# A change to a kernel

A Trainium2 kernel in raw Bass. Each change is traced through the code before it is run; then its result is given, and at the end why.

## The inputs

From the reference program:

~~~python
kernel_name = 'mk_gps_d1_gnn_r8_4760b7'
~~~

The reference program's inputs, by name, type and shape:

~~~text
x: float32 [6250, 256]
src: int32 [206250]
dst: int32 [206250]
L0_gnn_W: float32 [256, 256]
L0_gnn_b: float32 [256]
L0_gnn_a_src: float32 [4, 64]
L0_gnn_a_dst: float32 [4, 64]
L0_mix_Wqkv: float32 [768, 256]
L0_mix_ln1_g: float32 [256]
L0_mix_ln1_b: float32 [256]
L0_mix_W1: float32 [256, 256]
L0_mix_b1: float32 [256]
L0_mix_W2: float32 [256, 256]
L0_mix_b2: float32 [256]
L0_mix_ln2_g: float32 [256]
L0_mix_ln2_b: float32 [256]
L0_ffn_sW1: float32 [256, 256]
L0_ffn_sb1: float32 [256]
L0_ffn_sW2: float32 [256, 128]
L0_ffn_sb2: float32 [128]
L0_ffn_sW3: float32 [128, 256]
L0_ffn_sb3: float32 [256]
L0_ffn_eW1: float32 [4, 256, 128]
L0_ffn_eb1: float32 [4, 128]
L0_ffn_eW2: float32 [4, 128, 64]
L0_ffn_eb2: float32 [4, 64]
L0_ffn_eW3: float32 [4, 64, 256]
L0_ffn_eb3: float32 [4, 256]
L0_ffn_gW: float32 [256, 4]
L0_ffn_gb: float32 [4]
~~~

## The kernel

This version passes the check below. Parts that the changes do not touch are left out, as marked.

~~~python
import numpy as np
import concourse.bass as bass
from concourse import mybir
from contextlib import ExitStack
F32, BF16, I32, U16 = mybir.dt.float32, mybir.dt.bfloat16, mybir.dt.int32, mybir.dt.uint16
ALU = mybir.AluOpType
ACT = mybir.ActivationFunctionType
AX = mybir.AxisListType
ds = bass.ds
P = 128
N, C, H = 6250, 256, 4
HD = C // H
E_ALL = 206250
NB = -(-N // P)
TAIL = N - (NB - 1) * P
BATCH = 4
NBP = -(-NB // BATCH) * BATCH
ITERS = NBP // BATCH
TAIL_BATCH, LAST_BATCH = ITERS - 1, ITERS - 2
W4 = BATCH * P
NBK = NB + 1
TE = -(-E_ALL // P)
TE_LAST = E_ALL - (P - 1) * TE
SUB = 31
SUBS = (16, 15)
FIRST_UNITS, PART_UNITS = 2, 10
PARTS = (TE // SUB - FIRST_UNITS) // PART_UNITS
PART = PART_UNITS * SUB
G = 2
GR = G * P
GROUPS = 4
LOTS = 6
IT_MAX = -(-((E_ALL + NB * (GR - 1)) // GR) // (LOTS * GROUPS)) + 2 * ITERS
NG = (IT_MAX * LOTS + 4) * GROUPS
BLK_COLS = -(-NG // P)
LIST = (NG + 1) * GR
TB = C + H
NO_NODE = 200.0
NO_TARGET = NBP * P
TINY_SUM, BOUND_GAP, LOWER_BY, MAX_SWEEPS = 1e-20, 46.0, 40.0, 16000
EPS_LN, EPS_ATTN, SLOPE = 1e-5, 1e-6, 0.2
MH, MD = 8, 32
KVC = 132
SH1, SH2, EH1, EH2, NE = 256, 128, 128, 64, 4
BUCKETS_A_TURN = 10
assert NB - (ITERS - 1) * BATCH == 1
assert NBP - NB >= 2
assert TE == (FIRST_UNITS + PARTS * PART_UNITS) * SUB and sum(SUBS) == SUB
assert NBK % BUCKETS_A_TURN == 0 and NB <= NBK < P
def wait_freed(engine, semaphore, count):
    if not (isinstance(count, int) and count == 0):
        engine.wait_ge(semaphore, count)
def first_and_rest(engine, count, body):
    body(0)
    with engine.Fori(1, count) as it:
        body(it)
def stage_sort_and_mix(nc, A, sh):
    ctx = ExitStack()
    with ctx:
        sb = lambda name, shape, dt=F32: ctx.enter_context(nc.sbuf_tensor(name, shape, dt))
        sem = lambda name: ctx.enter_context(nc.semaphore(name))
        x = sb("x_all", [P, NBP, C])
        xn = sb("xn_all", [P, NBP, C])
        ident, iota_row, ones_row = sh["ident"], sh["iota_row"], sh["ones_row"]
        node_col = sh["node_col"]
        banks = [ctx.enter_context(nc.psum_tensor(f"bank1_{i}", [P, 512], F32)) for i in range(8)]
        pos = sb("pos", [P, TE], I32)
        payload = sb("payload", [P, TE, 2], I32)
        spare = xn[:, :, :].rearrange("p b c -> p (b c)")
        at = [0]
        def carve(words):
            at[0] += words
            return spare[:, at[0] - words:at[0]]
        src_i = carve(TE).bitcast(I32)
        dst_i = carve(TE).bitcast(I32)
        int_tmp = carve(TE).bitcast(I32)
        bucket = carve(TE // 2).bitcast(BF16)
        hit = [carve(TE // 2).bitcast(BF16) for i in range(2)]
        running = [carve(PART).bitcast(I32) for i in range(2)]
        places = carve(PART).bitcast(I32)
        pad_rows = carve(2 * (LIST // (2 * P))).rearrange("p (r w) -> p r w", w=2)
        grp_cmp = carve(BLK_COLS * (NB - 1))
        assert at[0] <= NBP * C
        counts = sb("counts", [P, NBK])
        totals = sb("totals", [P, NBK])
        grp_i = sb("grp_i", [P, NBK], I32)
        grp_end = sb("grp_end", [P, NBK])
        base = sb("base", [P, NBK])
        carry = sb("carry", [P, NBK])
        grp_no = sb("grp_no", [P, BLK_COLS])
        grp_blk = sb("grp_blk", [P, BLK_COLS])
        grp_blk_i = sb("grp_blk_i", [P, BLK_COLS], I32)
        it_cmp = sb("it_cmp", [P, ITERS, IT_MAX])
        it_end = sb("it_end", [P, ITERS + 1])
        it_least = sb("it_least", [P, ITERS])
        before = sb("before", [P, P])
        ones_sq = sb("ones_sq", [P, P])
        stage_pos = [sb(f"stage_pos{i}", [P, SUBS[i]], I32) for i in range(2)]
        stage_pay = [sb(f"stage_pay{i}", [P, SUBS[i], 2], I32) for i in range(2)]
        NW = 3 * C + 3 * C
        w_nat = sb("w_nat", [P, NW // P, C])
        wT = sb("wT", [P, 2, NW])
# ... lines 103 to 128 left out
        x1 = sb("x1", [P, BATCH, C])
        (s_pads_set, s_src, s_dst, s_x, s_w, s_misc, s_fill, s_filled, s_const) = map(sem, (
            "s_pads_set", "s_src", "s_dst", "s_x", "s_w", "s_misc", "s_fill", "s_filled", "s_const"))
        (s_counts, s_base, s_pos, s_staged0, s_staged1, s_scat0, s_scat1, s_blk, s_blkd, s_blkr) = map(sem, (
            "s_counts", "s_base", "s_pos", "s_staged0", "s_staged1", "s_scat0", "s_scat1", "s_blk", "s_blkd", "s_blkr"))
        (s_wtr, s_wtc, s_gw, s_gwc, s_kv0) = map(sem, ("s_wtr", "s_wtc", "s_gw", "s_gwc", "s_kv0"))
        (s_var, s_std, s_xn, s_tr, s_xT, s_g, s_wh, s_tab, s_kv, s_kmin, s_kexp, s_vc, s_kk, s_acc, s_nd) = map(sem, (
            "s_var", "s_std", "s_xn", "s_tr", "s_xT", "s_g", "s_wh", "s_tab", "s_kv", "s_kmin", "s_kexp", "s_vc",
# ... lines 137 to 139 left out
                            "s_x1", "s_tr3", "s_xT3", "s_h", "s_h1", "s_y2", "s_y2r"))
        s_dve, s_pool, s_xc, s_mixed, s_mout, s_zero_row = map(sem, (
            "s_dve", "s_pool", "s_xc", "s_mixed", "s_mout", "s_zero_row"))
        s_staged, s_scat = (s_staged0, s_staged1), (s_scat0, s_scat1)
        block = ctx.enter_context(nc.Block())
        @block.sync
        def _(sp):
            sp.wait_ge(s_pads_set, 4)
            for dst, src, s in ((src_i, A["src"], s_src), (dst_i, A["dst"], s_dst)):
                sp.dma_start(dst[0:P - 1, :], src[0:(P - 1) * TE].rearrange("(p t) -> p t", t=TE)).then_inc(s, 16)
                sp.dma_start(dst[P - 1:P, 0:TE_LAST],
                             src[(P - 1) * TE:E_ALL].rearrange("(p t) -> p t", p=1)).then_inc(s, 16)
            sp.dma_start(w_nat[:, 0:6, :], A["L0_mix_Wqkv"].rearrange("(a p) c -> p a c", p=P)).then_inc(s_w, 16)
            for i, name in enumerate(("L0_gnn_W", "L0_mix_W1", "L0_mix_W2")):
                sp.dma_start(w_nat[:, 6 + 2 * i:8 + 2 * i, :],
                             A[name].rearrange("(a p) c -> p a c", p=P)).then_inc(s_w, 16)
            for i, name in enumerate(("L0_gnn_a_dst", "L0_gnn_a_src")):
                for h in range(H):
                    sp.dma_start(a_mat[HD * (h % 2):HD * (h % 2) + HD, h // 2, H * i + h:H * i + h + 1],
                                 A[name][h, :].rearrange("(d a) -> d a", a=1)).then_inc(s_misc, 16)
            sp.dma_start(b_row[:, 0:C], A["L0_gnn_b"].rearrange("(a c) -> a c", a=1)).then_inc(s_misc, 16)
            sp.dma_start(b2_row[:, :], A["L0_mix_b2"].rearrange("(a c) -> a c", a=1)).then_inc(s_misc, 16)
            for dst, name in ((b_col, "L0_gnn_b"), (b1_col, "L0_mix_b1")):
                for a in range(2):
                    sp.dma_start(dst[:, a:a + 1],
                                 A[name][a * P:(a + 1) * P].rearrange("(p a) -> p a", a=1)).then_inc(s_misc, 16)
            for i, name in enumerate(("ln1_g", "ln1_b", "ln2_g", "ln2_b")):
                sp.dma_start(ln[:, i, :], A["L0_mix_" + name].partition_broadcast(P)).then_inc(s_misc, 16)
            sp.dma_start(x[:, 0:NB - 1, :],
                         A["x"][0:(NB - 1) * P, :].rearrange("(b p) c -> p b c", p=P)).then_inc(s_x, 16)
            sp.dma_start(x[0:TAIL, NB - 1, :], A["x"][(NB - 1) * P:N, :]).then_inc(s_x, 16)
            sp.dma_start(sh["table"][NO_TARGET:NO_TARGET + 1, :],
                         x[0:1, NB:NB + 2, :].rearrange("p b c -> p (b c)")[:, 0:TB]).then_inc(s_zero_row, 16)
            sp.wait_ge(s_fill, 2)
            for half in range(2):
                sp.dma_start(sh["list"][half * (LIST // 2):(half + 1) * (LIST // 2), :]
                             .rearrange("(p r) w -> p r w", p=P), pad_rows.bitcast(I32)).then_inc(s_filled, 16)
            def columns(it):
                first = 0
                for half, n in enumerate(SUBS):
                    wait_freed(sp, s_scat[half], it * (16 * n))
                    sp.dma_start(stage_pos[half][:, :], pos[:, ds(it * SUB + first, n)]).then_inc(s_staged[half], 16)
                    sp.dma_start(stage_pay[half][:, :, :], payload[:, ds(it * SUB + first, n), :])\
                        .then_inc(s_staged[half], 16)
                    first += n
            sp.wait_ge(s_pos, 1)
            first_and_rest(sp, FIRST_UNITS, columns)
            sp.wait_ge(s_blk, 1)
            sp.dma_start(sh["blk_dram"].rearrange("(p r) -> p r", r=BLK_COLS), grp_blk_i[:, :]).then_inc(s_blkd, 16)
            sp.wait_ge(s_blkd, 16)
            sp.dma_start(sh["blk"][0:1, :], sh["blk_dram"].rearrange("(a g) -> a g", a=1)).then_inc(s_blkr, 16)
            sp.wait_ge(s_blkr, 16)
            sp.wait_ge(s_zero_row, 16)
            for part in range(PARTS):
                sp.wait_ge(s_pos, part + 2)
                first = FIRST_UNITS + part * PART_UNITS
                with sp.Fori(first, first + PART_UNITS) as it:
                    columns(it)
        @block.gpsimd
        def _(pool):
            g = nc.gpsimd
            done = [0]
            def step(ins):
                done[0] += 1
                ins.then_inc(s_pool, 1)
                pool.wait_ge(s_pool, done[0])
            step(g.memset(ident[:, :], 0.0))
            step(g.affine_select(out=ident[:, :], in_=ident[:, :], compare_op=ALU.not_equal, fill=1.0, base=0,
                                 pattern=[[-1, P]], channel_multiplier=1))
            step(g.memset(ones_sq[:, :], 1.0))
            step(g.affine_select(out=before[:, :], in_=ones_sq[:, :], compare_op=ALU.is_gt, fill=0.0, base=0,
                                 pattern=[[1, P]], channel_multiplier=-1))
            step(g.iota(iota_row[:, :], [[1, P]], base=0, channel_multiplier=0, allow_small_or_imprecise_dtypes=True))
            step(g.iota(node_col[:, :], [[1, 1]], base=0, channel_multiplier=1, allow_small_or_imprecise_dtypes=True))
            step(g.iota(grp_no[:, :], [[1, BLK_COLS]], base=0, channel_multiplier=BLK_COLS,
                        allow_small_or_imprecise_dtypes=True))
            step(g.affine_select(out=tail_rows[:, :], in_=ones_sq[:, 0:1], compare_op=ALU.is_gt, fill=0.0, base=TAIL,
                                 pattern=[[0, 1]], channel_multiplier=-1))
            g.memset(ones_row[:, :], 1.0).then_inc(s_const, 1)
            g.memset(pad_rows[:, :, 0].bitcast(I32), NO_TARGET).then_inc(s_fill, 1)
            g.memset(pad_rows[:, :, 1], NO_NODE).then_inc(s_fill, 1)
            due = [pool.alloc_register(f"due_staged{half}") for half in range(2)]
            for half in range(2):
                pool.reg_mov(due[half], 32)
            pool.wait_ge(s_filled, 32)
            with pool.Fori(0, TE // SUB) as it:
                for half, n in enumerate(SUBS):
                    pool.wait_ge(s_staged[half], due[half])
                    pool.reg_add(due[half], due[half], 32)
                    for t in range(n):
                        g.indirect_dma_start(sh["list"], bass.IndirectOffsetOnAxis(ap=stage_pos[half][:, t:t + 1], axis=0),
                                             stage_pay[half][:, t, :], None).then_inc(s_scat[half], 16)
            for half, n in enumerate(SUBS):
                pool.wait_ge(s_scat[half], 16 * n * (TE // SUB))
        @block.vector
        def _(dve):
            v = nc.vector
            done = [0]
            def step(ins):
                done[0] += 1
                ins.then_inc(s_dve, 1)
                dve.wait_ge(s_dve, done[0])
            last_t = slice(TE_LAST, TE)
            v.memset(src_i[96:P, last_t], NB * P).then_inc(s_pads_set, 1)
            v.memset(dst_i[96:P, last_t], 0).then_inc(s_pads_set, 1)
            v.memset(a_mat[:, :, :], 0.0).then_inc(s_pads_set, 1)
            v.memset(x[:, NB - 1:NBP, :], 0.0).then_inc(s_pads_set, 1)
            dve.wait_ge(s_src, 32)
            step(v.tensor_scalar(int_tmp, src_i, 7, None, ALU.logical_shift_right))
            step(v.tensor_copy(bucket, int_tmp))
            dve.wait_ge(s_const, 1)
            with dve.Fori(0, NBK // BUCKETS_A_TURN) as turn:
                for i in range(BUCKETS_A_TURN):
                    b = turn * BUCKETS_A_TURN + i
                    if i >= 2:
                        dve.wait_ge(s_counts, b - 1)
                    v.tensor_scalar(hit[i % 2], bucket, iota_row[:, ds(b, 1)], 0.0, ALU.is_equal, ALU.add,
                                    accum_out=counts[:, ds(b, 1)]).then_inc(s_counts, 1)
                dve.wait_ge(s_counts, (turn + 1) * BUCKETS_A_TURN)
            step(v.tensor_scalar(int_tmp, src_i, P - 1, None, ALU.bitwise_and))
            step(v.tensor_copy(payload[:, :, 1].bitcast(F32), int_tmp))
            dve.wait_ge(s_dst, 32)
            step(v.tensor_copy(payload[:, :, 0], dst_i))
            dve.wait_ge(s_base, 1)
            step(v.tensor_scalar(totals[:, :], banks[7][:, 0:NBK], float(GR - 1), None, ALU.add))
            step(v.tensor_copy(grp_i[:, :], totals[:, :]))
            step(v.tensor_scalar(grp_i[:, :], grp_i[:, :], GR.bit_length() - 1, None, ALU.logical_shift_right))
            step(v.tensor_copy(totals[:, :], grp_i[:, :]))
            step(v.tensor_tensor_scan(grp_end[:, :], totals[:, :], totals[:, :], 0.0, ALU.add, ALU.bypass))
            step(v.tensor_copy(tail_groups[:, :], totals[:, NB - 1:NB]))
            step(v.tensor_scalar(grp_end[:, 0:NB - 1], grp_end[:, 0:NB - 1], tail_groups[:, 0:1], None, ALU.add))
            step(v.tensor_copy(grp_end[:, NB - 1:NB], tail_groups[:, :]))
            step(v.tensor_tensor(totals[:, :], grp_end[:, :], totals[:, :], ALU.subtract))
            step(v.memset(totals[:, NB:NBK], float(NG)))
            step(v.scalar_tensor_tensor(base[:, :], totals[:, :], float(GR), banks[7][:, 64:64 + NBK], ALU.mult, ALU.add))
            step(v.tensor_scalar(carry[:, :], base[:, :], -1.0, None, ALU.add))
            def part_places(first, width, number):
                def counted(ins):
                    done[0] += 1
                    ins.then_inc(s_dve, 1)
                with dve.Fori(0, NBK // BUCKETS_A_TURN) as turn:
                    done[0] = 0
                    dve.sem_clear(s_dve)
                    for pair in range(BUCKETS_A_TURN // 2):
                        buckets = [turn * BUCKETS_A_TURN + 2 * pair + i for i in range(2)]
                        so_far = 8 * pair
                        for i, b in enumerate(buckets):
                            if pair:
                                dve.wait_ge(s_dve, so_far - (0 if i else 3))
                            counted(v.tensor_scalar(hit[i][:, 0:width], bucket[:, ds(first, width)],
                                                    iota_row[:, ds(b, 1)], None, ALU.is_equal))
                        for i, b in enumerate(buckets):
                            dve.wait_ge(s_dve, so_far + 1 + i)
                            counted(v.tensor_tensor_scan(running[i][:, 0:width], hit[i][:, 0:width],
                                                         hit[i][:, 0:width], carry[:, ds(b, 1)],
                                                         ALU.add, ALU.bypass))
                        dve.wait_ge(s_dve, so_far + 3)
                        counted(v.copy_predicated(places[:, 0:width], hit[0][:, 0:width].bitcast(U16),
                                                  running[0][:, 0:width]))
                        counted(v.tensor_copy(carry[:, ds(buckets[0], 1)], running[0][:, width - 1:width]))
                        dve.wait_ge(s_dve, so_far + 4)
                        counted(v.tensor_copy(carry[:, ds(buckets[1], 1)], running[1][:, width - 1:width]))
                        dve.wait_ge(s_dve, so_far + 5)
                        counted(v.copy_predicated(places[:, 0:width], hit[1][:, 0:width].bitcast(U16),
                                                  running[1][:, 0:width]))
                    dve.wait_ge(s_dve, done[0])
                v.tensor_copy(pos[:, ds(first, width)], places[:, 0:width]).then_inc(s_pos, 1)
                dve.wait_ge(s_pos, number)
            part_places(0, FIRST_UNITS * SUB, 1)
            done[0] = 0
            dve.sem_clear(s_dve)
            ge = grp_cmp.rearrange("p (r b) -> p r b", b=NB - 1)
            step(v.tensor_tensor(ge, grp_no[:, :].unsqueeze(2).broadcast_to([P, BLK_COLS, NB - 1]),
                                 grp_end[:, 0:NB - 1].unsqueeze(1).broadcast_to([P, BLK_COLS, NB - 1]), ALU.is_ge))
# ... lines 314 to 316 left out
            step(v.tensor_tensor(grp_blk[:, :], grp_blk[:, :], grp_no[:, :], ALU.add))
            v.tensor_copy(grp_blk_i[:, :], grp_blk[:, :]).then_inc(s_blk, 1)
            for k in range(ITERS):
                last_block = BATCH * k - 1 if k else NB - 1
# ... lines 321 to 327 left out
            step(v.tensor_tensor_scan(it_cmp[:, :, 0], it_least[:, :], it_end[:, 1:ITERS + 1], 0.0, ALU.add, ALU.max))
            step(v.tensor_copy(it_end[:, 1:ITERS + 1], it_cmp[:, :, 0]))
            step(v.tensor_copy(sh["bounds"][:, :], it_end[0:1, :]))
            with dve.Fori(0, PARTS) as part:
                part_places(part * PART + FIRST_UNITS * SUB, PART, part + 2)
            done[0] = 0
            dve.sem_clear(s_dve)
            done[0] = 0
            dve.sem_clear(s_dve)
            step(v.memset(valid[:, :], 1.0))
# ... lines 338 to 342 left out
            dve.wait_ge(s_x, 32)
            dve.wait_ge(s_filled, 32)
            def one_turn(it):
                done[0] = 0
                dve.sem_clear(s_dve)
                for u in range(BATCH):
                    v.bn_stats(stats[:, u, :], x[:, ds(it * BATCH + u, 1), :].rearrange("p a c -> p (a c)"))\
                        .then_inc(s_dve, 1)
                done[0] += BATCH
                dve.wait_ge(s_dve, done[0])
                for u in range(BATCH):
                    v.bn_aggr(mv[:, u, :], stats[:, u, :]).then_inc(s_dve, 1)
                done[0] += BATCH
                dve.wait_ge(s_dve, done[0])
                v.tensor_scalar(inv[:, :], mv[:, :, 1], EPS_LN, None, ALU.add).then_inc(s_var, 1)
                dve.wait_ge(s_std, it + 1)
# ... lines 359 to 444 left out
        def _(act):
# ... lines 446 to 481 left out
            def one_turn(it):
                act.wait_ge(s_tr2, it + 1)
                for k in range(2):
                    last = s.copy(xT[:, k, :], banks[k][:, :])
                last.then_inc(s_xT2, 1)
                for m in range(2):
                    act.wait_ge(s_qmin, it * 2 + m + 1)
                    s.activation(q_min[:, m, :], q_min[:, m, :], ACT.Exp).then_inc(s_qexp, 1)
                act.wait_ge(s_var2, it * 2 + 1)
                s.activation(std[:, :], inv[:, :], ACT.Sqrt).then_inc(s_std2, 1)
                act.wait_ge(s_tr3, it + 1)
                for k in range(2):
                    last = s.copy(xT[:, k, :], banks[k][:, :])
                last.then_inc(s_xT3, 1)
                for m in range(2):
                    act.wait_ge(s_h, it * 2 + m + 1)
                    s.activation(qT[:, m, :], banks[2 + m][:, :], ACT.Gelu, bias=b1_col[:, m:m + 1]).then_inc(s_h1, 1)
                act.wait_ge(s_var2, it * 2 + 2)
                s.activation(std[:, :], inv[:, :], ACT.Sqrt).then_inc(s_std2, 1)
                if not isinstance(it, int):
                    mixed_out(it - 1)
# ... lines 503 to 508 left out
            mixed_out(ITERS - 1)
            act.wait_ge(s_mout, 16 * ITERS)
            act.wait_ge(s_tab, 16 * ITERS)
        @block.tensor
        def _(pe):
# ... lines 514 to 527 left out
            for o in range(2):
                last = t.matmul(banks[6][0:1, 16:24], b_col[:, o:o + 1], a_mat[:, o, :], start=o == 0, stop=o == 1)
            last.then_inc(s_gw, 1)
            pe.wait_ge(s_counts, NBK)
            t.matmul(banks[7][:, 0:NBK], ones_sq[:, :], counts[:, :], start=True, stop=True)
            t.matmul(banks[7][:, 64:64 + NBK], before[:, :], counts[:, :], start=True, stop=True).then_inc(s_base, 1)
            pe.wait_ge(s_gwc, 1)
            pe.wait_ge(s_kv0, 1)
            def one_turn(it):
# ... lines 537 to 542 left out
                for u in range(BATCH):
                    n = it * BATCH + u
                    wait_freed(pe, s_wh, it * BATCH + max(u - 1, 0))
                    for k in range(2):
                        t.matmul(banks[2 + u % 2][:, 0:C + 2 * H], xT[:, k, P * u:P * u + P], g_w[:, k, :],
                                 start=k == 0, stop=False)
                    t.matmul(banks[2 + u % 2][:, 0:C + 2 * H], ones_row[:, :], b_row[:, :], start=False, stop=True)\
                        .then_inc(s_g, 1)
                    wait_freed(pe, s_kk, it * BATCH + max(u - 1, 0))
                    wait_freed(pe, s_vc, it * BATCH + max(u - 1, 0))
                    for k in range(2):
                        last = t.matmul(banks[4 + u % 2][:, :], xT[:, k, P * u:P * u + P], wT[:, k, C:3 * C],
# ... lines 555 to 602 left out
def stage_edges_and_feed_forward(nc, A, sh):
    TILES = GROUPS * G
    QUAD = 4
    ctx = ExitStack()
    with ctx:
        sb = lambda name, shape, dt=F32: ctx.enter_context(nc.sbuf_tensor(name, shape, dt))
        sem = lambda name: ctx.enter_context(nc.semaphore(name))
        sems = lambda name, n: [sem(f"{name}{i}") for i in range(n)]
        banks = [ctx.enter_context(nc.psum_tensor(f"bank2_{i}", [P, 512], F32)) for i in range(8)]
        t8, ad, blk, bounds = sh["t8"], sh["ad"], sh["blk"], sh["bounds"]
        iota_row, node_col, ident = sh["iota_row"], sh["node_col"], sh["ident"]
# ... lines 614 to 644 left out
        s_dve = sem("s_dve2")
# ... lines 646 to 659 left out
        top = sb("top", [P, BATCH])
        gate = sb("gate", [P, BATCH, NE])
        gate_e = sb("gate_e", [P, BATCH, NE])
        cmp = sb("cmp", [P, BATCH, NE, NE])
        cmp2 = sb("cmp2", [P, BATCH, NE, NE])
        wgt = sb("wgt", [P, BATCH, NE])
        wT = sb("wT3", [NE + 1, W4])
        h2, he1, he2 = sb("h2", [P, W4]), sb("he1", [P, NE, W4]), sb("he2", [P, 2, W4])
# ... lines 668 to 678 left out
        def is_tail(batch):
            return isinstance(batch, int) and batch == TAIL_BATCH
# ... lines 681 to 781 left out
        def _(pool):
            g = nc.gpsimd
            pool.wait_ge(s_max, 2)
            g.partition_all_reduce(ad_top[:, :], ad_max[:, :], P, sh["RMAX"]).then_inc(s_top, 1)
            due = [pool.alloc_register(f"due_col{l}") for l in range(LOTS)]
            for l in range(LOTS):
                pool.reg_mov(due[l], 16)
            def gathers(it, l):
                wait_freed(pool, s_mul[l], it * GROUPS)
                pool.wait_ge(s_col[l], due[l])
                pool.reg_add(due[l], due[l], 16)
                for t in range(TILES):
                    g.indirect_dma_start(
                        gathered[:, l, t, :], None, sh["table"],
                        bass.IndirectOffsetOnAxis(ap=col[l][:, t // G, t % G, 0:1], axis=0)).then_inc(s_gath[l], 16)
            def sweep_gathers(group):
                take(pool, w_col, 16)
                for k in range(G):
                    g.indirect_dma_start(
                        sweep_rows[:, k, :], None, sh["table"],
                        bass.IndirectOffsetOnAxis(ap=sweep_col[:, k, 0:1], axis=0)).then_inc(w_rows, 16)
            gathers(0, 0)
            pool.wait_ge(s_plan, 1)
            collect(pool, sweep_gathers)
            for l in range(1, LOTS):
                gathers(0, l)
            g.memset(expert_rows[:, :], 1.0).then_inc(s_pool, 1)
            pool.wait_ge(s_pool, 1)
            g.affine_select(out=expert_rows[:, :], in_=expert_rows[:, :], compare_op=ALU.is_ge, fill=0.0, base=0,
                            pattern=[[1, NE * EH2]], channel_multiplier=-EH2).then_inc(s_pool, 1)
            pool.wait_ge(s_pool, 2)
            g.affine_select(out=expert_rows[:, :], in_=expert_rows[:, :], compare_op=ALU.is_gt, fill=0.0, base=EH2,
                            pattern=[[-1, NE * EH2]], channel_multiplier=EH2).then_inc(s_set, 1)
            g.memset(lower[:, :, :], 1.0).then_inc(s_pool, 1)
            pool.wait_ge(s_pool, 3)
            g.affine_select(out=lower[:, :, :], in_=lower[:, :, :], compare_op=ALU.is_gt, fill=0.0, base=0,
                            pattern=[[1, NE], [-1, NE]], channel_multiplier=0).then_inc(s_set, 1)
            end = pool.value_load(bounds[0:1, ITERS:ITERS + 1], min_val=2, max_val=IT_MAX - 1)
            with pool.Fori(1, end) as it:
                for l in range(LOTS):
                    gathers(it, l)
            with pool.Fori(end, pool.snap(end + 1)) as it:
                for l in range(2):
                    gathers(it, l)
# ... lines 826 to 1067 left out
        def _(dve):
            v = nc.vector
            done = [0]
            def step(ins):
                done[0] += 1
                ins.then_inc(s_dve, 1)
                dve.wait_ge(s_dve, done[0])
# ... lines 1075 to 1170 left out
            def piece(slot, it):
# ... lines 1172 to 1176 left out
                def step(ins):
                    ff_done[0] += 1
                    ins.then_inc(s_ff, 1)
                    dve.wait_ge(s_ff, turn * FF_STEPS + ff_done[0])
# ... lines 1181 to 1239 left out
                elif slot == 9:
                    for a in range(2):
                        dve.wait_ge(s_he2, turn * 2 + a + 1)
                        dve.wait_ge(s_wb, turn * 2 + a + 1)
                        v.tensor_tensor(he2[:, a, 0:w], he2[:, a, 0:w], (f0, f3)[a][:, 0:w], ALU.mult).then_inc(s_hw, 1)
                elif slot == PIECES - 1:
                    assert ff_done[0] == FF_STEPS
                    for u in range(n):
                        dve.wait_ge(s_o, before + u + 1)
                        v.tensor_tensor(xo[:, u, :], x[:, u, :], out_banks[u][:, 0:C], ALU.add).then_inc(s_x, 1)
            weigh(0, 0)
# ... lines 1251 to 1256 left out
PIECES = 2 * LOTS
FF_STEPS = 16
def graph_layer(nc, A):
    ctx = ExitStack()
    with ctx:
        sb = lambda name, shape, dt=F32: ctx.enter_context(nc.sbuf_tensor(name, shape, dt))
        sh = {
            "ident": sb("ident", [P, P]), "iota_row": sb("iota_row", [P, P]), "ones_row": sb("ones_row", [1, P]),
            "node_col": sb("node_col", [P, 1]),
            "t8": sb("t8", [P, NBP, 2 * H]),
            "ad": sb("ad", [P, NBP, H]),
            "blk": sb("blk", [1, P * BLK_COLS], I32),
            "bounds": sb("bounds", [1, ITERS + 1], I32),
            "table": nc.dram_tensor("table", (NBP * P + 1, TB), F32, kind="Internal").ap(),
            "mixed": nc.dram_tensor("mixed", (NBP * P, C), F32, kind="Internal").ap(),
            "edge_scores": nc.dram_tensor("edge_scores", (LIST, H), F32, kind="Internal").ap(),
            "list": nc.dram_tensor("edge_list", (LIST, 2), I32, kind="Internal").ap(),
            "blk_dram": nc.dram_tensor("blk_dram", (P * BLK_COLS,), I32, kind="Internal").ap(),
            "RMAX": bass.bass_isa.ReduceOp.max,
        }
        stage_sort_and_mix(nc, A, sh)
        stage_edges_and_feed_forward(nc, A, sh)
_INS = ["x", "src", "dst", "L0_gnn_W", "L0_gnn_b", "L0_gnn_a_src", "L0_gnn_a_dst", "L0_mix_Wqkv", "L0_mix_ln1_g",
# ... lines 1280 to 1282 left out
def kernel(**inputs):
# ... lines 1284 to 1287 left out
    for name in _INS:
        a = np.ascontiguousarray(inputs[name])
        arrays[f"in_{name}"] = a
        args[name] = nc.dram_tensor(f"in_{name}", a.shape, mybir.dt.from_np(a.dtype), kind="ExternalInput").ap()
    args["out"] = nc.dram_tensor("out", (N, C), F32, kind="ExternalOutput").ap()
# ... lines 1293 to 1296 left out
~~~

## The check

Each version is built for the chip and then run in the instruction-level simulator with its race detector on. The run must end, and the outputs must be finite and agree with the reference within bounds. A version can fail by a data race, a semaphore race, a deadlock, NaN or inf, wrong values, a read of memory that it has not written, or a refusal by the build. The simulator fills memory that was never written with NaN and refuses most reads of bytes that still belong to an earlier tile.

## Change 1, to the kernel above

~~~diff
--- before.py
+++ after.py
@@ -21,19 +21,22 @@
 NBK = NB + 1
 TE = -(-E_ALL // P)
 TE_LAST = E_ALL - (P - 1) * TE
-SUB = 31
-SUBS = (16, 15)
-FIRST_UNITS, PART_UNITS = 2, 10
-PARTS = (TE // SUB - FIRST_UNITS) // PART_UNITS
-PART = PART_UNITS * SUB
+Q = 8
+WINDOWS = (TE + (Q - 1) * NB) // Q
+SLOTS = 2048
+PAD_SLOTS = (Q - 1) * NB
+PART, PARTS = WINDOWS // 4, 4
+DEAD = 63
+FLIGHT = 16
 G = 2
 GR = G * P
 GROUPS = 4
 LOTS = 6
-IT_MAX = -(-((E_ALL + NB * (GR - 1)) // GR) // (LOTS * GROUPS)) + 2 * ITERS
+IT_MAX = -(-((P * WINDOWS * Q + NB * (GR - 1)) // GR) // (LOTS * GROUPS)) + 2 * ITERS
 NG = (IT_MAX * LOTS + 4) * GROUPS
 BLK_COLS = -(-NG // P)
-LIST = (NG + 1) * GR
+LIST = NG * GR
+DEAD_WINDOWS = P * WINDOWS
 TB = C + H
 NO_NODE = 200.0
 NO_TARGET = NBP * P
@@ -42,11 +45,11 @@
 MH, MD = 8, 32
 KVC = 132
 SH1, SH2, EH1, EH2, NE = 256, 128, 128, 64, 4
-BUCKETS_A_TURN = 10
 assert NB - (ITERS - 1) * BATCH == 1
 assert NBP - NB >= 2
-assert TE == (FIRST_UNITS + PARTS * PART_UNITS) * SUB and sum(SUBS) == SUB
-assert NBK % BUCKETS_A_TURN == 0 and NB <= NBK < P
+assert TE + PAD_SLOTS <= SLOTS and WINDOWS == PART * PARTS and GR % Q == 0
+assert NO_TARGET == 52 * P and NB * P <= 1 << 13 and NO_TARGET < 1 << 13
+assert NB <= NBK < P
 def wait_freed(engine, semaphore, count):
     if not (isinstance(count, int) and count == 0):
         engine.wait_ge(semaphore, count)
@@ -64,8 +67,8 @@
         ident, iota_row, ones_row = sh["ident"], sh["iota_row"], sh["ones_row"]
         node_col = sh["node_col"]
         banks = [ctx.enter_context(nc.psum_tensor(f"bank1_{i}", [P, 512], F32)) for i in range(8)]
-        pos = sb("pos", [P, TE], I32)
-        payload = sb("payload", [P, TE, 2], I32)
+        pos = sb("pos", [P, WINDOWS], I32)
+        payload = sb("payload", [P, WINDOWS * Q, 2], I32)
         spare = xn[:, :, :].rearrange("p b c -> p (b c)")
         at = [0]
         def carve(words):
@@ -73,20 +76,27 @@
             return spare[:, at[0] - words:at[0]]
         src_i = carve(TE).bitcast(I32)
         dst_i = carve(TE).bitcast(I32)
-        int_tmp = carve(TE).bitcast(I32)
+        lookup = spare[:, 0:PART * NBK].rearrange("p (w b) -> p w b", b=NBK)
+        assert PART * NBK <= 2 * TE
         bucket = carve(TE // 2).bitcast(BF16)
-        hit = [carve(TE // 2).bitcast(BF16) for i in range(2)]
-        running = [carve(PART).bitcast(I32) for i in range(2)]
-        places = carve(PART).bitcast(I32)
+        keys = [carve(SLOTS) for i in range(2)]
+        int_tmp = keys[1][:, 0:TE].bitcast(I32)
+        hit = [keys[1][:, i * (TE // 2):(i + 1) * (TE // 2)].bitcast(BF16) for i in range(2)]
         pad_rows = carve(2 * (LIST // (2 * P))).rearrange("p (r w) -> p r w", w=2)
         grp_cmp = carve(BLK_COLS * (NB - 1))
         assert at[0] <= NBP * C
+        key_of = sb("key_of", [P, NB], I32)
+        lives = sb("lives", [P, NB, Q - 1], BF16)
+        win_i = sb("win_i", [P, WINDOWS], I32)
+        win_b = sb("win_b", [P, WINDOWS])
+        pos_f = sb("pos_f", [P, PART])
+        runs = sb("runs", [P, NB])
+        run_end = sb("run_end", [P, NB])
+        shift = sb("shift", [P, NBK])
         counts = sb("counts", [P, NBK])
         totals = sb("totals", [P, NBK])
         grp_i = sb("grp_i", [P, NBK], I32)
         grp_end = sb("grp_end", [P, NBK])
-        base = sb("base", [P, NBK])
-        carry = sb("carry", [P, NBK])
         grp_no = sb("grp_no", [P, BLK_COLS])
         grp_blk = sb("grp_blk", [P, BLK_COLS])
         grp_blk_i = sb("grp_blk_i", [P, BLK_COLS], I32)
@@ -95,8 +105,6 @@
         it_least = sb("it_least", [P, ITERS])
         before = sb("before", [P, P])
         ones_sq = sb("ones_sq", [P, P])
-        stage_pos = [sb(f"stage_pos{i}", [P, SUBS[i]], I32) for i in range(2)]
-        stage_pay = [sb(f"stage_pay{i}", [P, SUBS[i], 2], I32) for i in range(2)]
         NW = 3 * C + 3 * C
         w_nat = sb("w_nat", [P, NW // P, C])
         wT = sb("wT", [P, 2, NW])
@@ -129,8 +137,8 @@
         x1 = sb("x1", [P, BATCH, C])
         (s_pads_set, s_src, s_dst, s_x, s_w, s_misc, s_fill, s_filled, s_const) = map(sem, (
             "s_pads_set", "s_src", "s_dst", "s_x", "s_w", "s_misc", "s_fill", "s_filled", "s_const"))
-        (s_counts, s_base, s_pos, s_staged0, s_staged1, s_scat0, s_scat1, s_blk, s_blkd, s_blkr) = map(sem, (
-            "s_counts", "s_base", "s_pos", "s_staged0", "s_staged1", "s_scat0", "s_scat1", "s_blk", "s_blkd", "s_blkr"))
+        (s_counts, s_runs, s_base, s_pos, s_scat0, s_scat1, s_blk, s_blkd, s_blkr) = map(sem, (
+            "s_counts", "s_runs", "s_base", "s_pos", "s_scat0", "s_scat1", "s_blk", "s_blkd", "s_blkr"))
         (s_wtr, s_wtc, s_gw, s_gwc, s_kv0) = map(sem, ("s_wtr", "s_wtc", "s_gw", "s_gwc", "s_kv0"))
         (s_var, s_std, s_xn, s_tr, s_xT, s_g, s_wh, s_tab, s_kv, s_kmin, s_kexp, s_vc, s_kk, s_acc, s_nd) = map(sem, (
             "s_var", "s_std", "s_xn", "s_tr", "s_xT", "s_g", "s_wh", "s_tab", "s_kv", "s_kmin", "s_kexp", "s_vc",
@@ -140,7 +148,7 @@
                             "s_x1", "s_tr3", "s_xT3", "s_h", "s_h1", "s_y2", "s_y2r"))
         s_dve, s_pool, s_xc, s_mixed, s_mout, s_zero_row = map(sem, (
             "s_dve", "s_pool", "s_xc", "s_mixed", "s_mout", "s_zero_row"))
-        s_staged, s_scat = (s_staged0, s_staged1), (s_scat0, s_scat1)
+        s_scat = (s_scat0, s_scat1)
         block = ctx.enter_context(nc.Block())
         @block.sync
         def _(sp):
@@ -174,27 +182,12 @@
             for half in range(2):
                 sp.dma_start(sh["list"][half * (LIST // 2):(half + 1) * (LIST // 2), :]
                              .rearrange("(p r) w -> p r w", p=P), pad_rows.bitcast(I32)).then_inc(s_filled, 16)
-            def columns(it):
-                first = 0
-                for half, n in enumerate(SUBS):
-                    wait_freed(sp, s_scat[half], it * (16 * n))
-                    sp.dma_start(stage_pos[half][:, :], pos[:, ds(it * SUB + first, n)]).then_inc(s_staged[half], 16)
-                    sp.dma_start(stage_pay[half][:, :, :], payload[:, ds(it * SUB + first, n), :])\
-                        .then_inc(s_staged[half], 16)
-                    first += n
-            sp.wait_ge(s_pos, 1)
-            first_and_rest(sp, FIRST_UNITS, columns)
             sp.wait_ge(s_blk, 1)
             sp.dma_start(sh["blk_dram"].rearrange("(p r) -> p r", r=BLK_COLS), grp_blk_i[:, :]).then_inc(s_blkd, 16)
             sp.wait_ge(s_blkd, 16)
-            sp.dma_start(sh["blk"][0:1, :], sh["blk_dram"].rearrange("(a g) -> a g", a=1)).then_inc(s_blkr, 16)
+            sp.dma_start(sh["blk"][0:1, :], sh["blk_dram"][0:NG].rearrange("(a g) -> a g", a=1)).then_inc(s_blkr, 16)
             sp.wait_ge(s_blkr, 16)
             sp.wait_ge(s_zero_row, 16)
-            for part in range(PARTS):
-                sp.wait_ge(s_pos, part + 2)
-                first = FIRST_UNITS + part * PART_UNITS
-                with sp.Fori(first, first + PART_UNITS) as it:
-                    columns(it)
         @block.gpsimd
         def _(pool):
             g = nc.gpsimd
@@ -211,6 +204,7 @@
                                  pattern=[[1, P]], channel_multiplier=-1))
             step(g.iota(iota_row[:, :], [[1, P]], base=0, channel_multiplier=0, allow_small_or_imprecise_dtypes=True))
             step(g.iota(node_col[:, :], [[1, 1]], base=0, channel_multiplier=1, allow_small_or_imprecise_dtypes=True))
+            step(g.iota(key_of[:, :], [[1, NB]], base=0, channel_multiplier=0))
             step(g.iota(grp_no[:, :], [[1, BLK_COLS]], base=0, channel_multiplier=BLK_COLS,
                         allow_small_or_imprecise_dtypes=True))
             step(g.affine_select(out=tail_rows[:, :], in_=ones_sq[:, 0:1], compare_op=ALU.is_gt, fill=0.0, base=TAIL,
@@ -218,19 +212,18 @@
             g.memset(ones_row[:, :], 1.0).then_inc(s_const, 1)
             g.memset(pad_rows[:, :, 0].bitcast(I32), NO_TARGET).then_inc(s_fill, 1)
             g.memset(pad_rows[:, :, 1], NO_NODE).then_inc(s_fill, 1)
-            due = [pool.alloc_register(f"due_staged{half}") for half in range(2)]
+            pool.wait_ge(s_filled, 32)
+            for w in range(WINDOWS):
+                if w % PART == 0:
+                    pool.wait_ge(s_pos, w // PART + 1)
+                turn, half = w // (2 * FLIGHT), w // FLIGHT % 2
+                if w % FLIGHT == 0 and turn:
+                    pool.wait_ge(s_scat[half], 16 * FLIGHT * turn)
+                g.indirect_dma_start(sh["windows"], bass.IndirectOffsetOnAxis(ap=pos[:, w:w + 1], axis=0),
+                                     payload[:, w * Q:w * Q + Q, :].rearrange("p e w -> p (e w)"), None)\
+                    .then_inc(s_scat[half], 16)
             for half in range(2):
-                pool.reg_mov(due[half], 32)
-            pool.wait_ge(s_filled, 32)
-            with pool.Fori(0, TE // SUB) as it:
-                for half, n in enumerate(SUBS):
-                    pool.wait_ge(s_staged[half], due[half])
-                    pool.reg_add(due[half], due[half], 32)
-                    for t in range(n):
-                        g.indirect_dma_start(sh["list"], bass.IndirectOffsetOnAxis(ap=stage_pos[half][:, t:t + 1], axis=0),
-                                             stage_pay[half][:, t, :], None).then_inc(s_scat[half], 16)
-            for half, n in enumerate(SUBS):
-                pool.wait_ge(s_scat[half], 16 * n * (TE // SUB))
+                pool.wait_ge(s_scat[half], 16 * sum(w // FLIGHT % 2 == half for w in range(WINDOWS)))
         @block.vector
         def _(dve):
             v = nc.vector
@@ -240,74 +233,98 @@
                 ins.then_inc(s_dve, 1)
                 dve.wait_ge(s_dve, done[0])
             last_t = slice(TE_LAST, TE)
-            v.memset(src_i[96:P, last_t], NB * P).then_inc(s_pads_set, 1)
-            v.memset(dst_i[96:P, last_t], 0).then_inc(s_pads_set, 1)
+            v.memset(src_i[96:P, last_t], DEAD * P).then_inc(s_pads_set, 1)
+            v.memset(dst_i[96:P, last_t], NO_TARGET).then_inc(s_pads_set, 1)
             v.memset(a_mat[:, :, :], 0.0).then_inc(s_pads_set, 1)
             v.memset(x[:, NB - 1:NBP, :], 0.0).then_inc(s_pads_set, 1)
             dve.wait_ge(s_src, 32)
             step(v.tensor_scalar(int_tmp, src_i, 7, None, ALU.logical_shift_right))
             step(v.tensor_copy(bucket, int_tmp))
             dve.wait_ge(s_const, 1)
-            with dve.Fori(0, NBK // BUCKETS_A_TURN) as turn:
-                for i in range(BUCKETS_A_TURN):
-                    b = turn * BUCKETS_A_TURN + i
-                    if i >= 2:
-                        dve.wait_ge(s_counts, b - 1)
-                    v.tensor_scalar(hit[i % 2], bucket, iota_row[:, ds(b, 1)], 0.0, ALU.is_equal, ALU.add,
-                                    accum_out=counts[:, ds(b, 1)]).then_inc(s_counts, 1)
-                dve.wait_ge(s_counts, (turn + 1) * BUCKETS_A_TURN)
-            step(v.tensor_scalar(int_tmp, src_i, P - 1, None, ALU.bitwise_and))
-            step(v.tensor_copy(payload[:, :, 1].bitcast(F32), int_tmp))
+            for b in range(NB):
+                if b >= 2:
+                    dve.wait_ge(s_counts, b - 1)
+                v.tensor_scalar(hit[b % 2], bucket, iota_row[:, b:b + 1], 0.0, ALU.is_equal, ALU.add,
+                                accum_out=counts[:, b:b + 1]).then_inc(s_counts, 1)
+            dve.wait_ge(s_counts, NB)
+            step(v.tensor_scalar(runs[:, :], counts[:, 0:NB], float(Q - 1), None, ALU.add))
+            step(v.tensor_copy(grp_i[:, 0:NB], runs[:, :]))
+            step(v.tensor_scalar(grp_i[:, 0:NB], grp_i[:, 0:NB], Q.bit_length() - 1, None, ALU.logical_shift_right))
+            v.tensor_copy(runs[:, :], grp_i[:, 0:NB]).then_inc(s_runs, 1)
+            dve.wait_ge(s_runs, 1)
+            step(v.scalar_tensor_tensor(counts[:, 0:NB], runs[:, :], float(Q), counts[:, 0:NB], ALU.mult, ALU.subtract))
+            step(v.tensor_tensor(lives[:, :, :], counts[:, 0:NB].unsqueeze(2).broadcast_to([P, NB, Q - 1]),
+                                 iota_row[:, 0:Q - 1].unsqueeze(1).broadcast_to([P, NB, Q - 1]), ALU.is_gt))
+            real, rest = keys[0][:, 0:TE].bitcast(I32), keys[0][:, TE:SLOTS].bitcast(I32)
+            step(v.memset(rest, DEAD))
+            for words in (rest, key_of[:, :]):
+                step(v.tensor_scalar(words, words, 1 << 9, 13, ALU.bitwise_or, ALU.logical_shift_left))
+                step(v.tensor_scalar(words, words, NO_TARGET >> 7, 7, ALU.bitwise_or, ALU.logical_shift_left))
+            step(v.copy_predicated(rest[:, 0:PAD_SLOTS].rearrange("p (b j) -> p b j", j=Q - 1),
+                                   lives[:, :, :].bitcast(U16),
+                                   key_of[:, :].unsqueeze(2).broadcast_to([P, NB, Q - 1])))
+            step(v.tensor_scalar(real, src_i, 1 << 16, 13, ALU.bitwise_or, ALU.logical_shift_left))
             dve.wait_ge(s_dst, 32)
-            step(v.tensor_copy(payload[:, :, 0], dst_i))
+            step(v.tensor_tensor(real, real, dst_i, ALU.bitwise_or))
+            now = 0
+            for log in range(1, SLOTS.bit_length()):
+                size = 1 << log
+                half = size // 2
+                while half:
+                    of, to = keys[now], keys[1 - now]
+                    if 2 * half == size:
+                        left = of.rearrange("p (n b) -> p n b", b=size)[:, :, 0:half]
+                        right = of.rearrange("p (n b) -> p n b", b=size)[:, :, size - 1:half - 1:-1]
+                    else:
+                        left = of.rearrange("p (n t d) -> p n t d", t=2, d=half)[:, :, 0, :]
+                        right = of.rearrange("p (n t d) -> p n t d", t=2, d=half)[:, :, 1, :]
+                    low = to.rearrange("p (n t d) -> p n t d", t=2, d=half)[:, :, 0, :]
+                    high = to.rearrange("p (n t d) -> p n t d", t=2, d=half)[:, :, 1, :]
+                    done[0] += 2
+                    v.tensor_tensor(low, left, right, ALU.min).then_inc(s_dve, 1)
+                    v.tensor_tensor(high, left, right, ALU.max).then_inc(s_dve, 1)
+                    dve.wait_ge(s_dve, done[0])
+                    now = 1 - now
+                    half //= 2
+            assert now == 0
+            entries = keys[0][:, 0:WINDOWS * Q].bitcast(I32)
+            other = keys[1][:, 0:WINDOWS * Q]
+            v.tensor_scalar(win_i[:, :], entries.rearrange("p (w e) -> p w e", e=Q)[:, :, 0], 20, DEAD,
+                            ALU.logical_shift_right, ALU.bitwise_and)
+            v.tensor_scalar(payload[:, :, 0], entries, (1 << 13) - 1, None, ALU.bitwise_and)
+            step(v.tensor_scalar(other.bitcast(I32), entries, 13, P - 1, ALU.logical_shift_right, ALU.bitwise_and))
+            v.tensor_copy(win_b[:, :], win_i[:, :])
+            step(v.tensor_copy(payload[:, :, 1].bitcast(F32), other.bitcast(I32)))
+            step(v.tensor_scalar(win_b[:, :], win_b[:, :], float(NB), None, ALU.min))
+            step(v.tensor_scalar(other, payload[:, :, 0], float(NO_TARGET), NO_NODE, ALU.is_ge, ALU.mult))
+            step(v.tensor_tensor(payload[:, :, 1].bitcast(F32), payload[:, :, 1].bitcast(F32), other, ALU.add))
             dve.wait_ge(s_base, 1)
-            step(v.tensor_scalar(totals[:, :], banks[7][:, 0:NBK], float(GR - 1), None, ALU.add))
-            step(v.tensor_copy(grp_i[:, :], totals[:, :]))
-            step(v.tensor_scalar(grp_i[:, :], grp_i[:, :], GR.bit_length() - 1, None, ALU.logical_shift_right))
-            step(v.tensor_copy(totals[:, :], grp_i[:, :]))
-            step(v.tensor_tensor_scan(grp_end[:, :], totals[:, :], totals[:, :], 0.0, ALU.add, ALU.bypass))
+            step(v.tensor_scalar(totals[:, 0:NB], banks[7][:, 0:NB], float(GR // Q - 1), None, ALU.add))
+            step(v.tensor_copy(grp_i[:, 0:NB], totals[:, 0:NB]))
+            step(v.tensor_scalar(grp_i[:, 0:NB], grp_i[:, 0:NB], (GR // Q).bit_length() - 1, None,
+                                 ALU.logical_shift_right))
+            step(v.tensor_copy(totals[:, 0:NB], grp_i[:, 0:NB]))
+            step(v.tensor_tensor_scan(grp_end[:, 0:NB], totals[:, 0:NB], totals[:, 0:NB], 0.0, ALU.add, ALU.bypass))
             step(v.tensor_copy(tail_groups[:, :], totals[:, NB - 1:NB]))
             step(v.tensor_scalar(grp_end[:, 0:NB - 1], grp_end[:, 0:NB - 1], tail_groups[:, 0:1], None, ALU.add))
             step(v.tensor_copy(grp_end[:, NB - 1:NB], tail_groups[:, :]))
-            step(v.tensor_tensor(totals[:, :], grp_end[:, :], totals[:, :], ALU.subtract))
-            step(v.memset(totals[:, NB:NBK], float(NG)))
-            step(v.scalar_tensor_tensor(base[:, :], totals[:, :], float(GR), banks[7][:, 64:64 + NBK], ALU.mult, ALU.add))
-            step(v.tensor_scalar(carry[:, :], base[:, :], -1.0, None, ALU.add))
-            def part_places(first, width, number):
-                def counted(ins):
-                    done[0] += 1
-                    ins.then_inc(s_dve, 1)
-                with dve.Fori(0, NBK // BUCKETS_A_TURN) as turn:
-                    done[0] = 0
-                    dve.sem_clear(s_dve)
-                    for pair in range(BUCKETS_A_TURN // 2):
-                        buckets = [turn * BUCKETS_A_TURN + 2 * pair + i for i in range(2)]
-                        so_far = 8 * pair
-                        for i, b in enumerate(buckets):
-                            if pair:
-                                dve.wait_ge(s_dve, so_far - (0 if i else 3))
-                            counted(v.tensor_scalar(hit[i][:, 0:width], bucket[:, ds(first, width)],
-                                                    iota_row[:, ds(b, 1)], None, ALU.is_equal))
-                        for i, b in enumerate(buckets):
-                            dve.wait_ge(s_dve, so_far + 1 + i)
-                            counted(v.tensor_tensor_scan(running[i][:, 0:width], hit[i][:, 0:width],
-                                                         hit[i][:, 0:width], carry[:, ds(b, 1)],
-                                                         ALU.add, ALU.bypass))
-                        dve.wait_ge(s_dve, so_far + 3)
-                        counted(v.copy_predicated(places[:, 0:width], hit[0][:, 0:width].bitcast(U16),
-                                                  running[0][:, 0:width]))
-                        counted(v.tensor_copy(carry[:, ds(buckets[0], 1)], running[0][:, width - 1:width]))
-                        dve.wait_ge(s_dve, so_far + 4)
-                        counted(v.tensor_copy(carry[:, ds(buckets[1], 1)], running[1][:, width - 1:width]))
-                        dve.wait_ge(s_dve, so_far + 5)
-                        counted(v.copy_predicated(places[:, 0:width], hit[1][:, 0:width].bitcast(U16),
-                                                  running[1][:, 0:width]))
-                    dve.wait_ge(s_dve, done[0])
-                v.tensor_copy(pos[:, ds(first, width)], places[:, 0:width]).then_inc(s_pos, 1)
-                dve.wait_ge(s_pos, number)
-            part_places(0, FIRST_UNITS * SUB, 1)
-            done[0] = 0
-            dve.sem_clear(s_dve)
+            step(v.tensor_tensor(totals[:, 0:NB], grp_end[:, 0:NB], totals[:, 0:NB], ALU.subtract))
+            step(v.scalar_tensor_tensor(shift[:, 0:NB], totals[:, 0:NB], float(GR // Q), banks[7][:, 64:64 + NB],
+                                        ALU.mult, ALU.add))
+            step(v.tensor_tensor_scan(run_end[:, :], runs[:, :], runs[:, :], 0.0, ALU.add, ALU.bypass))
+            step(v.tensor_tensor(run_end[:, :], run_end[:, :], runs[:, :], ALU.subtract))
+            step(v.tensor_tensor(shift[:, 0:NB], shift[:, 0:NB], run_end[:, :], ALU.subtract))
+            step(v.tensor_scalar(shift[:, NB:NBK], node_col[:, :], float(WINDOWS), float(LIST // Q), ALU.mult, ALU.add))
+            for part in range(PARTS):
+                mine = slice(part * PART, (part + 1) * PART)
+                step(v.tensor_tensor(lookup, win_b[:, mine].unsqueeze(2).broadcast_to([P, PART, NBK]),
+                                     iota_row[:, 0:NBK].unsqueeze(1).broadcast_to([P, PART, NBK]), ALU.is_equal))
+                step(v.tensor_tensor(lookup, lookup, shift[:, :].unsqueeze(1).broadcast_to([P, PART, NBK]), ALU.mult))
+                step(v.tensor_reduce(pos_f[:, :], lookup, AX.X, ALU.add))
+                step(v.scalar_tensor_tensor(pos_f[:, :], pos_f[:, :], float(part * PART), iota_row[:, 0:PART],
+                                            ALU.add, ALU.add))
+                v.tensor_copy(pos[:, mine], pos_f[:, :]).then_inc(s_pos, 1)
+                dve.wait_ge(s_pos, part + 1)
             ge = grp_cmp.rearrange("p (r b) -> p r b", b=NB - 1)
             step(v.tensor_tensor(ge, grp_no[:, :].unsqueeze(2).broadcast_to([P, BLK_COLS, NB - 1]),
                                  grp_end[:, 0:NB - 1].unsqueeze(1).broadcast_to([P, BLK_COLS, NB - 1]), ALU.is_ge))
@@ -328,10 +345,6 @@
             step(v.tensor_tensor_scan(it_cmp[:, :, 0], it_least[:, :], it_end[:, 1:ITERS + 1], 0.0, ALU.add, ALU.max))
             step(v.tensor_copy(it_end[:, 1:ITERS + 1], it_cmp[:, :, 0]))
             step(v.tensor_copy(sh["bounds"][:, :], it_end[0:1, :]))
-            with dve.Fori(0, PARTS) as part:
-                part_places(part * PART + FIRST_UNITS * SUB, PART, part + 2)
-            done[0] = 0
-            dve.sem_clear(s_dve)
             done[0] = 0
             dve.sem_clear(s_dve)
             step(v.memset(valid[:, :], 1.0))
@@ -528,9 +541,9 @@
             for o in range(2):
                 last = t.matmul(banks[6][0:1, 16:24], b_col[:, o:o + 1], a_mat[:, o, :], start=o == 0, stop=o == 1)
             last.then_inc(s_gw, 1)
-            pe.wait_ge(s_counts, NBK)
-            t.matmul(banks[7][:, 0:NBK], ones_sq[:, :], counts[:, :], start=True, stop=True)
-            t.matmul(banks[7][:, 64:64 + NBK], before[:, :], counts[:, :], start=True, stop=True).then_inc(s_base, 1)
+            pe.wait_ge(s_runs, 1)
+            t.matmul(banks[7][:, 0:NB], ones_sq[:, :], runs[:, :], start=True, stop=True)
+            t.matmul(banks[7][:, 64:64 + NB], before[:, :], runs[:, :], start=True, stop=True).then_inc(s_base, 1)
             pe.wait_ge(s_gwc, 1)
             pe.wait_ge(s_kv0, 1)
             def one_turn(it):
@@ -660,8 +673,8 @@
         top = sb("top", [P, BATCH])
         gate = sb("gate", [P, BATCH, NE])
         gate_e = sb("gate_e", [P, BATCH, NE])
-        cmp = sb("cmp", [P, BATCH, NE, NE])
-        cmp2 = sb("cmp2", [P, BATCH, NE, NE])
+        cmp, cmp2 = (ad[:, :, :].rearrange("p b h -> p (b h)")[:, i * BATCH * NE * NE:(i + 1) * BATCH * NE * NE]
+                     .rearrange("p (b e f) -> p b e f", e=NE, f=NE) for i in range(2))
         wgt = sb("wgt", [P, BATCH, NE])
         wT = sb("wT3", [NE + 1, W4])
         h2, he1, he2 = sb("h2", [P, W4]), sb("he1", [P, NE, W4]), sb("he2", [P, 2, W4])
@@ -1260,17 +1273,19 @@
     ctx = ExitStack()
     with ctx:
         sb = lambda name, shape, dt=F32: ctx.enter_context(nc.sbuf_tensor(name, shape, dt))
+        edge_list = nc.dram_tensor("edge_list", ((LIST + DEAD_WINDOWS * Q) * 2,), I32, kind="Internal").ap()
         sh = {
             "ident": sb("ident", [P, P]), "iota_row": sb("iota_row", [P, P]), "ones_row": sb("ones_row", [1, P]),
             "node_col": sb("node_col", [P, 1]),
             "t8": sb("t8", [P, NBP, 2 * H]),
             "ad": sb("ad", [P, NBP, H]),
-            "blk": sb("blk", [1, P * BLK_COLS], I32),
+            "blk": sb("blk", [1, NG], I32),
             "bounds": sb("bounds", [1, ITERS + 1], I32),
             "table": nc.dram_tensor("table", (NBP * P + 1, TB), F32, kind="Internal").ap(),
             "mixed": nc.dram_tensor("mixed", (NBP * P, C), F32, kind="Internal").ap(),
             "edge_scores": nc.dram_tensor("edge_scores", (LIST, H), F32, kind="Internal").ap(),
-            "list": nc.dram_tensor("edge_list", (LIST, 2), I32, kind="Internal").ap(),
+            "list": edge_list[0:LIST * 2].rearrange("(e w) -> e w", w=2),
+            "windows": edge_list.rearrange("(q e) -> q e", e=2 * Q),
             "blk_dram": nc.dram_tensor("blk_dram", (P * BLK_COLS,), I32, kind="Internal").ap(),
             "RMAX": bass.bass_isa.ReduceOp.max,
         }
~~~

### Trace

1. Hunks in order.
 - Constants: `Q`, `WINDOWS`, `SLOTS`, `PART`, `DEAD`, `FLIGHT`; new `IT_MAX`, `NG`, `LIST`; `NBK` asserts.
 - Buffers: `pos`, `payload` resized; `lookup`, `keys`, `int_tmp`, `hit` carved from `xn`; new `key_of`, `lives`, `win_i`, `win_b`, `pos_f`, `runs`, `run_end`, `shift`; `base`, `carry` and stage buffers removed.
 - Semaphores: `s_runs` added, `s_staged*` removed.
 - SP: both `columns` loops removed; `blk` read cut to `NG`.
 - Pool: `key_of` iota; 244 static scatters of eight-entry windows.
 - DVE: pads, counts, a bitonic sort, window positions.
 - PE: bank 7 matmuls take `runs`.
 - Stage 2: `cmp`, `cmp2` become views of `ad`.
 - Layer: `edge_list` has views `list` and `windows`; `blk` is `[1, NG]`.

2. Numbers. NB=49, NBK=50, TE=1612, TE_LAST=1526. WINDOWS=(1612+343)//8=244, PART=61, and 4*61=244. IT_MAX: 128*1952=249856, plus 49*255=12495, gives 262351//256=1024; ceil(1024/24)=43; 43+26=69. NG=(414+4)*4=1672, BLK_COLS=14, LIST=428032. Every assert holds: 1612+343=1955<=2048 and 256%8=0.

3. Carve total: 1612+1612+806+4096+3344+672=12142 words, under 13312. `lookup` needs 61*50=3050, under 3224, so it covers only `src_i` and `dst_i`. Their last reader is `step(v.tensor_tensor(real, real, dst_i, ALU.bitwise_or))`, a waited step, before the first `lookup` write. `int_tmp` is read into `bucket` by a waited step before `hit` overwrites it, and `dve.wait_ge(s_counts, NB)` closes the hits before the sort writes `keys[1]`.

4. Does each partition fit 1952 entries? Each bucket count rounds up to a multiple of 8; the total is at most 1955 and a multiple of 8, so at most 1952. Partition 127 has 1526 real edges and 86 dead ones, whose source is 63*128=8064; no counted bucket matches 63. The fit holds.

5. Key layout. A real key is `(65536|src)<<13 | dst`: bit 29, bucket at 20..25, node at 13..19, target at 0..12. A pad is `(b|512)<<13`, then `|52`, `<<7`: bucket at 20, flag at 29, low part 52*128=6656=NO_TARGET. The layouts agree. Are float `min` and `max` safe on them? Bit 29 sets the exponent field to 64 and bits 23..25 add at most 7, so every key is a normal positive float and float order is integer order. The shifts and ORs run on I32 views, and the Trainium skill (DVE scalar operands page) states that logical shifts and OR are exact on the 32-bit lane.

6. Could `copy_predicated` round a pad key through fp32? The old use carried only small integers, so it proves nothing here. A pad key has its top bit at 29 and its lowest set bit at 9 or above: 21 significant bits, exact in fp32 either way. The mask is `lives` (BF16 1.0 or 0.0) viewed as U16, shape 49 by 7, matching `rest[:, 0:343]`. For a bucket of 13 edges, runs=2, 16-13=3, so j=0,1,2 are live. The rest of `rest` stays DEAD.

7. Sort. size=2, half=1: right is `[1:0:-1]`, element 1; low takes the min, high the max. size=4: half=2 compares elements 0,1 with 3,2, then half=1 compares neighbours. Ascending halves joined with the second reversed are bitonic, and storing the max at position i leaves a bitonic half. The last trips are size=2048 with half from 1024 down to 1. Passes: 1+2+...+11=66, even, so `now == 0` holds. Each pass adds 2 to `done[0]` and waits for both increments, so no pass overwrites unread data. The reversed operand has step -1; element steps are signed on this engine according to the VectorE mode description. All 2048 words of `keys[0]` have a writer.

8. Decode. The first two instructions carry no increment; the third does and is waited on. Is `win_i` finished before `v.tensor_copy(win_b[:, :], win_i[:, :])`? The skill describes the VectorE queue as strict FIFO, with the next operation starting after the pipe empties, so completion of the third covers the earlier two. `win_b` likewise precedes the waited payload copy. `other` is first the integer node, then the float addend, with a waited copy between. Pads become node 200, target 6656: the same harmless record as `pad_rows`.

9. Matmuls. PE waits `s_runs` 1, incremented by the `runs` write. `ones_sq` and `before` are ordered because DVE passed `s_const`, which follows Pool's waited steps. `banks[7]` columns 0:49 and 64:113 lie in one bank; DVE reads after `s_base`. `counts` is changed after `s_runs`, but PE no longer reads it. The second operand of `scalar_tensor_tensor` is the only PSUM input.

10. Positions. Windows per group=32: (sum+31)>>5 gives groups, the tail bucket first. `shift` = start*32 + windows of lower partitions - own run start; adding w gives a unique window. Part 0, w=0 adds 0; part 2 adds 122+w; the last adds 183+60=243. Dead windows start at 428032/8=53504, with offset p*244+w at most 31231; `windows` has 84736 rows. All indices stay in bounds and no index repeats, which meets the skill's DMA rule on unique scatter indices. All values are below 2^24.

11. Pool scatters. w=0 waits `s_pos` 1, w=61 waits 2, w=183 waits 4; payload is complete before `s_pos` 1. w=32 waits `s_scat[0]`>=256, exactly the 16 issued there; w=48 waits `s_scat[1]`>=256; w=240 waits `s_scat[1]`>=1792, again all 112 issued. The totals are 128 and 116 scatters, 2048 and 1856. No partial count can satisfy a wait. The fill of `list` precedes by `pool.wait_ge(s_filled, 32)`; the fill rows are 2*128*1672=428032. Sources `pos` and `payload` are separate tensors from `xn`, so later `xn` writes cannot disturb them.

12. Removed waits: SP's `s_scat` and `s_pos` waits and Pool's `s_staged` waits go together with their increments. The remaining `sem_clear(s_dve)` follows waited steps. `blk` receives 1672 of 1792 words. Its readers are left out; `NG` covers all lots plus four, and the old extra group served only the dead bucket.

13. Space. Stage 1 changes by -1368+680-93-100 words, plus 918 new and 97 from larger tables, plus `blk` 136: about +270 words. The full total cannot be formed. In stage 2 `blk` adds 544 bytes and the `cmp` views save 512.

14. `ad` holds 208 words and the views take 0..127. Could gating destroy scores still needed? `s_max` and `ad_max` show a maximum taken before the edge loop; other readers of `ad` are left out. This remains a residual risk, together with the builder's handling of the reversed slice.

15. Weighing: no printed line gives a fault. The riskiest new access is the scatter into `windows`, closed by the unique `shift` plus w and the `s_scat` and `s_filled` waits. The forecast is a pass, with doubt left for unseen `ad` readers and the SBUF total.

Verdict before the run: it passes the check (chance of passing: 79 in 100).

### Result

The version passed the check. It also gave the right result on a Trainium2 chip.

## Why change 1 passed

A near version failed with a semaphore race:

~~~text
SemaphoreRace: Pool (I-240) waits for semaphore $113 s_scat >= 128, which can be met by Pool (I-120) (incremented it to 16), Pool (I-123) (incremented it to 32), Pool (I-126) (incremented it to 48), Pool (I-129) (incremented it to 64), Pool (I-132) (incremented it to 80), Pool (I-135) (incremented it to 96), Pool (I-138) (incremented it to 112), Pool (I-141) (incremented it to 128) and also by Pool (I-216) (incremented it to 528), Pool (I-219) (incremented it to 544), Pool (I-222) (incremented it to 560), Pool (I-225) (incremented it to 576), Pool (I-228) (incremented it to 592), Pool (I-231) (incremented it to 608), Pool (I-234) (incremented it to 624), Pool (I-237) (incremented it to 640): [cut]
~~~

From that version to this one:

~~~diff
--- before.py
+++ after.py
@@ -28,4 +28,5 @@
 PART, PARTS = WINDOWS // 4, 4
 DEAD = 63
+FLIGHT = 16
 G = 2
 GR = G * P
@@ -137,6 +138,6 @@
         (s_pads_set, s_src, s_dst, s_x, s_w, s_misc, s_fill, s_filled, s_const) = map(sem, (
             "s_pads_set", "s_src", "s_dst", "s_x", "s_w", "s_misc", "s_fill", "s_filled", "s_const"))
-        (s_counts, s_runs, s_base, s_pos, s_scat, s_blk, s_blkd, s_blkr) = map(sem, (
-            "s_counts", "s_runs", "s_base", "s_pos", "s_scat", "s_blk", "s_blkd", "s_blkr"))
+        (s_counts, s_runs, s_base, s_pos, s_scat0, s_scat1, s_blk, s_blkd, s_blkr) = map(sem, (
+            "s_counts", "s_runs", "s_base", "s_pos", "s_scat0", "s_scat1", "s_blk", "s_blkd", "s_blkr"))
         (s_wtr, s_wtc, s_gw, s_gwc, s_kv0) = map(sem, ("s_wtr", "s_wtc", "s_gw", "s_gwc", "s_kv0"))
         (s_var, s_std, s_xn, s_tr, s_xT, s_g, s_wh, s_tab, s_kv, s_kmin, s_kexp, s_vc, s_kk, s_acc, s_nd) = map(sem, (
@@ -148,4 +149,5 @@
         s_dve, s_pool, s_xc, s_mixed, s_mout, s_zero_row = map(sem, (
             "s_dve", "s_pool", "s_xc", "s_mixed", "s_mout", "s_zero_row"))
+        s_scat = (s_scat0, s_scat1)
         block = ctx.enter_context(nc.Block())
         @block.sync
@@ -215,10 +217,12 @@
                 if w % PART == 0:
                     pool.wait_ge(s_pos, w // PART + 1)
-                if w % Q == 0 and w > 4 * Q:
-                    pool.wait_ge(s_scat, 16 * (w - 4 * Q))
+                turn, half = w // (2 * FLIGHT), w // FLIGHT % 2
+                if w % FLIGHT == 0 and turn:
+                    pool.wait_ge(s_scat[half], 16 * FLIGHT * turn)
                 g.indirect_dma_start(sh["windows"], bass.IndirectOffsetOnAxis(ap=pos[:, w:w + 1], axis=0),
                                      payload[:, w * Q:w * Q + Q, :].rearrange("p e w -> p (e w)"), None)\
-                    .then_inc(s_scat, 16)
-            pool.wait_ge(s_scat, 16 * WINDOWS)
+                    .then_inc(s_scat[half], 16)
+            for half in range(2):
+                pool.wait_ge(s_scat[half], 16 * sum(w // FLIGHT % 2 == half for w in range(WINDOWS)))
         @block.vector
         def _(dve):
~~~

The easiest place to break is the throttling of the 244 window scatters that Pool issues, up to 32 of which can be in flight at once in the passing version. A DMA's +16 arrives as separate engine increments, and the skill's DMA page says two DMAs in flight that share a semaphore can fill each other's count.

The near version waited `pool.wait_ge(s_scat, 16 * (w - 4 * Q))`. At w=40 that is 128, while 40 scatters had been issued, up to 640. The message lists the first eight (16 to 128) and also the 33rd to 40th (528 to 640) as able to meet the wait, so 128 does not prove that the first eight landed.

The passing version alternates two semaphores per 16 scatters and waits for everything issued on that half: `pool.wait_ge(s_scat[half], 16 * FLIGHT * turn)`. At w=32 it needs 256 from exactly 16 scatters. At w=240 it needs 1792 from exactly 112. The final counts, 2048 and 1856, are also full totals (128 and 116 scatters). No partial mix reaches any of them.

The deciding rule comes from the message and the DMA page: a wait must require every increment issued so far on its semaphore, except those ordered after the increments it counts. The other new risks hold by code: float-ordered keys, unique window indices, and `dve.wait_ge(s_pos, part + 1)` with Pool's `s_pos` waits.

The trace in hindsight. Step 11 decided it; its counts recompute.

Step 8: "with the next operation starting after the pipe empties" is false. The VectorE page says an operation that is not held starts earlier, and that DRAIN is no visibility fence. What covers `win_i` and `win_b` is the waited step after each write, a semaphore wait, which that page measured as removing staleness.

Step 12: SP's `s_scat` and `s_pos` waits "go together with their increments" is false. Only the `s_staged` increments went; DVE still increments `s_pos` and Pool still increments `s_scat`.

Steps 12 to 14 leaned on left-out readers of `blk` and `ad` and an unformed space total. The pass and the chip's right result settle those, and the reversed slice, for this input.

To carry over. When many DMAs in flight are throttled by a semaphore count, check at each wait that the threshold equals all increments issued so far on that semaphore, leaving out only those ordered after the increments it counts. A threshold below that total, as in the near version, can be met by later DMAs that are not so ordered.
